# A change to a kernel

A Trainium2 kernel in Tile. Each change is traced through the code before it is run; then its result is given, and at the end why.

## The inputs

The reference program's inputs, by name, type and shape:

~~~text
x: float32 [32, 128, 2048]
cond_128: float32 [32, 128]
fside_S_0: float32 [128]
L0_cond_W0: float32 [128, 128]
L0_cond_b0: float32 [128]
L0_cond_W1: float32 [128, 128]
L0_cond_b1: float32 [128]
L0_cond_W2: float32 [128, 8]
L0_cond_b2: float32 [8]
L0_cond_weight: float32 [8, 128, 128, 1]
L0_cond_bias_k: float32 [8, 128]
L0_ffn_W: float32 [2048, 2048]
L0_ffn_bias: float32 [2048]
L0_ffn_A: float32 [16, 16, 2048]
L0_ffn_Bf: float32 [16, 2048, 16]
L0_ffn_coeffs: float32 [16]
L0_ffn_scales: float32 [16]
L1_cond_weight: float32 [128, 32, 9]
L1_cond_c_weight: float32 [128, 128]
L1_ffn_up: float32 [16, 128, 512]
L1_ffn_down: float32 [16, 512, 128]
L1_ffn_perm: int32 [2048]
~~~

## The kernel

This version passes the check below. Parts that the changes do not touch are left out, as marked.

~~~python
from contextlib import ExitStack
import concourse.bass as bass
import concourse.tile as tile
from concourse import mybir
from concourse.masks import make_identity
from concourse._compat import with_exitstack
FP = mybir.dt.float32
I32 = mybir.dt.int32
AF = mybir.ActivationFunctionType
ALU = mybir.AluOpType
AX = mybir.AxisListType
PSUM = bass.MemoryType.PSUM
DRAM = bass.MemoryType.DRAM
P = 128
B = 32
L = 2048
QW = 512
KEXP = 8
GR = 4
GC = 32
TAPS = 9
NPH = 4
NK = 4
NM = QW // NK
NQ = QW // 2
NCH = L // P
NH = 16
MC = 4
GB = 4
NG = B // GB
GT = GB * P
SLOTS = 24
SMALLS = (
    ("cond", B), ("W0", P), ("b0", 1), ("W1", P), ("b1", 1), ("W2", KEXP), ("b2", KEXP),
    ("bias_k", KEXP), ("cw", GR * P), ("fside", GR),
)
ROUNDS = ("P1", "P2", "P6", "P7", "P5", "P3", "P4")
THIRD = ("P2", "P6", "P7", "P5", "P3")
SKIP = (("P6", 3),)
@with_exitstack
def adaln_ffn_kernel(
    ctx: ExitStack,
    tc: tile.TileContext,
    x: bass.AP,
    xT: bass.AP,
    smalls: bass.AP,
    mixT: bass.AP,
    WT: bass.AP,
    fbias: bass.AP,
    A: bass.AP,
    BfT: bass.AP,
    coeffs: bass.AP,
    toep: bass.AP,
    ffw: bass.AP,
    perm: bass.AP,
    out: bass.AP,
):
    nc = tc.nc
    dram = ctx.enter_context(tc.tile_pool(name="dram", bufs=1, space=DRAM))
    const = ctx.enter_context(tc.tile_pool(name="const", bufs=1))
    agp = ctx.enter_context(tc.tile_pool(name="agp", bufs=2))
    big = ctx.enter_context(tc.tile_pool(name="big", bufs=SLOTS))
    psum = ctx.enter_context(tc.tile_pool(name="psum", bufs=1, space=PSUM))
    banks = [psum.tile([P, QW], FP, name=f"bank{i}", tag=f"bank{i}") for i in range(8)]
    def slot(name, shape=(P, L)):
        return big.tile(list(shape), FP, name=name, tag="s")
    def bank():
        return banks.pop(0)
    def done(*ps):
        banks.extend(ps)
    def halves(t):
        return [t[:, r * NQ : (r + 1) * NQ] for r in range(2)]
    def scratch(name, shape=(P, L)):
        return dram.tile(list(shape), FP, name=name, tag=name)
# ... lines 75 to 91 left out
    ident = const.tile([B, B], FP, name="ident", tag="ident")
    make_identity(nc, ident)
    mix = const.tile([P, KEXP, P], FP, name="mix", tag="mix")
    att_bc = const.tile([P, B * KEXP], FP, name="att_bc", tag="att_bc")
    aggb = const.tile([P, B], FP, name="aggb", tag="aggb")
    ctxb = const.tile([P, GR, B], FP, name="ctxb", tag="ctxb")
    ctx34 = const.tile([P, GR, B], FP, name="ctx34", tag="ctx34")
    pos = const.tile([P, NH], I32, name="pos", tag="pos")
    row = const.tile([P, NH], I32, name="row", tag="row")
    orow = const.tile([P, NG, NH], I32, name="orow", tag="orow")
    wsc = const.tile([P, 2], FP, name="wsc", tag="wsc")
    cs = const.tile([P, 4], FP, name="cs", tag="cs")
    a_sb = [slot(f"a_sb{h}", (P, 2, 2, 4, P)) for h in range(2)]
    bf_sb = [slot(f"bf_sb{h}", (P, 2, 2, QW)) for h in range(2)]
    def a_load(h, k0, k1):
        for ki in range(2):
            i0 = (2 * h + ki) * QW
            nc.sync.dma_start(
                a_sb[h][:, :, ki, k0:k1].rearrange("p c k i -> p c (k i)"),
                A[:, :, i0 + k0 * P : i0 + k1 * P],
            )
    def a_scale(h, k0, k1):
        for c in range(2):
            cols = a_sb[h][:, c, :, k0:k1]
            nc.vector.tensor_scalar(cols, cols, wsc[:, c : c + 1], None, ALU.mult)
    def b_load(h, q, o0=0, n=QW):
        i0 = (2 * h + q) * QW + o0
        nc.sync.dma_start(bf_sb[h][:, :, q, o0 : o0 + n], BfT[:, :, i0 : i0 + n])
    def warm_up():
        t = slot("warm", (P, QW))
        nc.vector.memset(t, 0.0)
        pw = bank()
        for _ in range(2):
            nc.tensor.matmul(pw, lhsT=t[:, 0:P], rhs=t, start=True, stop=True)
        done(pw)
    wsum = slot("wsum", (P, 2, 2, QW))
    def w_load(kh, oh, kc):
        t = slot(f"w_{kh}{oh}{kc}", (P, 2, 2, QW))
        nc.sync.dma_start(t.rearrange("p k o c -> p (k o c)"), WT[kh, oh, kc])
        return t
    def w_store(k, t):
        nc.gpsimd.dma_start(wb_d[k], t.rearrange("p k o c -> p (k o c)"))
    def w_make(k, t, between=lambda: None):
        kh, oh, kc = k
        for oi in range(2):
            for ki in range(2):
                pw = bank()
                n = QW // 2 if k == (0, 0, 0) and oi == 0 else QW
                for o0 in range(0, QW, n):
                    for c in range(2):
                        nc.tensor.matmul(
                            pw[:, o0 : o0 + n], lhsT=a_sb[kh][:, c, ki, kc],
                            rhs=bf_sb[oh][:, c, oi, o0 : o0 + n], start=(c == 0), stop=(c == 1),
                        )
                nc.vector.tensor_tensor(t[:, ki, oi], pw, t[:, ki, oi], ALU.add)
                done(pw)
                between()
        w_store(k, t)
    def a_combine(kh, tt):
        s = slot(f"sa_{kh}", (P, 4, 4, P))
        x11, x12, x21, x22 = (a_sb[kh][:, c, ki] for ki in range(2) for c in range(2))
        tt(s[:, 0], x21, x22, ALU.add)
        tt(s[:, 1], s[:, 0], x11, ALU.subtract)
        tt(s[:, 2], x11, x21, ALU.subtract)
        tt(s[:, 3], x12, s[:, 1], ALU.subtract)
        return {
            "P1": x11, "P2": x12, "P3": s[:, 3], "P4": x22,
            "P5": s[:, 0], "P6": s[:, 1], "P7": s[:, 2],
        }
    def b_combine(oh, tt):
# ... lines 162 to 165 left out
        ]
        def part():
            if parts:
                tt(*parts.pop(0), ALU.subtract)
        return part, {
            "P1": b11, "P2": b21, "P3": b22, "P4": t[:, 3],
            "P5": t[:, 0], "P6": t[:, 1], "P7": t[:, 2],
        }
    def w_make_two(ks, ts, sa, tb):
        pxs, pys, pzs = ([bank() for _ in ks] for _ in range(3))
        def product(n, ps, first, last, ki, oi):
            for (_, _, kc), p, t in zip(ks, ps, ts):
                nc.tensor.matmul(
                    p, lhsT=sa[n][:, kc], rhs=tb[n], start=first, stop=last, skip_group_check=True
                )
                nc.vector.tensor_tensor(t[:, ki, oi], p, t[:, ki, oi], ALU.add)
        product("P1", pxs, True, False, 0, 0)
        product("P2", pzs, True, True, 0, 0)
        done(*pzs)
        product("P6", pxs, False, False, 0, 1)
        product("P5", pys, True, False, 1, 1)
        product("P7", pxs, False, False, 1, 1)
        product("P3", pys, False, True, 0, 1)
        done(*pys)
        product("P4", pxs, False, True, 1, 0)
        done(*pxs)
        for k, t in zip(ks, ts):
            w_store(k, t)
    def row_sums(oh, t):
        for ki in range(2):
            nc.vector.tensor_tensor(wsum[:, oh], wsum[:, oh], t[:, ki], ALU.add)
    def inner_weights(name, ts, between=lambda kc: None):
        t1, t2, t4 = (slot(f"{name}_t{k}", (P, 4, QW)) for k in (1, 2, 4))
        tt = nc.gpsimd.tensor_tensor
        for kc, t in enumerate(ts):
            between(kc)
            b11, b12, b21, b22 = (t[:, ki, oi] for ki in range(2) for oi in range(2))
            tt(t1[:, kc], b12, b11, ALU.subtract)
            tt(t2[:, kc], b22, t1[:, kc], ALU.subtract)
            tt(t4[:, kc], b21, t2[:, kc], ALU.subtract)
        for t in ts:
            tt(t[:, 0, 1], t[:, 1, 1], t[:, 0, 1], ALU.subtract)
        return {
            "t4": t4,
            "P1": [t[:, 0, 0] for t in ts], "P2": [t[:, 1, 0] for t in ts],
            "P3": [t[:, 1, 1] for t in ts], "P7": [t[:, 0, 1] for t in ts],
            "P4": [t4[:, kc] for kc in range(4)], "P5": [t1[:, kc] for kc in range(4)],
            "P6": [t2[:, kc] for kc in range(4)],
        }
    def x_load(g, tp, kh):
        t = slot(f"xt_{g}{tp}{kh}", (P, 2, 2, QW))
        nc.sync.dma_start(t.rearrange("p k s c -> p (k s c)"), xT[g, tp, kh])
        return t
    def part_load(n, g, shape=(P, 2, 2, QW)):
        t = slot(f"{n}_{g}", shape)
        nc.sync.dma_start(t.rearrange("p k s c -> p (k s c)"), part_d[n, g])
        return t
    def part_store(n, g, t, eng=nc.gpsimd):
        eng.dma_start(part_d[n, g], t.rearrange("p k s c -> p (k s c)"))
    def pieces(out, a, b, op):
        for i in range(2):
            for j in range(2):
                nc.gpsimd.tensor_tensor(out[:, i, j], a[:, i, j], b[:, i, j], op)
    def x_loads(r, g):
        return {
            "P1": lambda: [x_load(g, 0, 0)],
            "P2": lambda: [x_load(g, 0, 1)],
            "P6": lambda: [x_load(g, 1, 0), x_load(g, 1, 1), x_load(g, 0, 0)],
            "P7": lambda: [part_load("s3", g)] if 1 < g < 6 else [x_load(g, 0, 0), x_load(g, 1, 0)],
            "P5": lambda: [part_load("s1", g)],
            "P4": lambda: [x_load(g, 1, 1)],
            "P3": lambda: [x_load(g, 0, 1), part_load("s2", g)],
        }[r]()
    def x_combine(r, g, ts):
        a = ts[0]
        tt = nc.gpsimd.tensor_tensor
        if r == "P6":
            b, c, a = ts
            pieces(b, b, c, ALU.add)
            part_store("s1", g, b)
            pieces(a, b, a, ALU.subtract)
            part_store("s2", g, a)
        elif len(ts) > 1:
            pieces(a, a, ts[1], ALU.subtract)
        xa[steps.index((r, g))] = a
        s = slot(f"s_{r}{g}", (P, 4, QW))
        a11, a12, a21, a22 = a[:, 0, 0], a[:, 1, 0], a[:, 0, 1], a[:, 1, 1]
        tt(s[:, 0], a21, a22, ALU.add)
        tt(s[:, 1], s[:, 0], a11, ALU.subtract)
        tt(s[:, 2], a11, a21, ALU.subtract)
        tt(s[:, 3], a12, s[:, 1], ALU.subtract)
        return {
            "P1": a11, "P2": a12, "P3": s[:, 3], "P4": a22,
            "P5": s[:, 0], "P6": s[:, 1], "P7": s[:, 2],
        }
    xa = {}
    SUMS = {
        "P1": (None, ("c00", "c01"), None),
        "P2": (None, ("c00",), ALU.add),
        "P6": (None, ("c01",), ALU.add),
        "P7": ("c01", ("c11", "c10"), None),
        "P5": (None, ("c01", "c11"), ALU.add),
        "P3": (None, ("c01",), ALU.add),
        "P4": ("c10", ("c10",), None),
    }
    def sum_store(r, g, acc):
        for n in SUMS[r][1]:
            if SUMS[r][2]:
                nc.gpsimd.dma_start(
                    part_d[n, g], acc.rearrange("p k s c -> p (k s c)"), accum_op=SUMS[r][2]
                )
            else:
                part_store(n, g, acc, nc.sync)
    def put(acc, fresh, si, oi, ps):
        to = acc[:, si, oi]
        if (si, oi) in fresh:
            nc.vector.tensor_tensor(to, ps, to, ALU.add)
        else:
            nc.scalar.copy(to, ps)
            fresh.update([(si, oi), (si, oi, 0), (si, oi, 1)])
    def begin(r, g, old):
        if old is not None:
            return old, {(si, oi, *h) for si in range(2) for oi in range(2) for h in ((), (0,), (1,))}
        return slot(f"m_{r}{g}", (P, 2, 2, QW)), set()
    def multiply(r, g, lhs, rhs, acc, between):
        px, py, pz = bank(), bank(), bank()
        acc, fresh = acc
        def add(si, oi, ps):
            put(acc, fresh, si, oi, ps)
        def product(k, ps, first, last):
            for kc in range(4):
                nc.tensor.matmul(
                    ps, lhsT=lhs[k][:, bass.ts(kc, P)], rhs=rhs[k][kc],
                    start=first and kc == 0, stop=last and kc == 3, skip_group_check=True,
                )
        product("P1", px, True, False)
        add(0, 0, px)
        between(0)
        product("P2", pz, True, True)
        add(0, 0, pz)
        done(pz)
        between(1)
        product("P6", px, False, False)
        add(0, 1, px)
        between(2)
        product("P5", py, True, False)
        add(1, 1, py)
        between(3)
        product("P7", px, False, False)
        add(1, 1, px)
        between(4)
        product("P3", py, False, True)
        add(0, 1, py)
        done(py)
        between(5)
        product("P4", px, False, True)
        add(1, 0, px)
        done(px)
        stores.append((r, g, acc))
    def third_weights(name, rhs):
        ops, quarters = [], []
        for i, k in enumerate(("P2", "P4")):
            t = slot(f"{name}_q{i}", (P, 4, 2, NQ))
            q = {"P1": [], "P2": [], "P3": [], "P4": [], "P5": [], "P6": [], "P7": []}
            for kc in range(2):
                (r11, r12), (r21, r22) = (halves(rhs[k][2 * h + kc]) for h in range(2))
                for n, r in zip(q, (r11, r21, r22, t[:, 3, kc], t[:, 0, kc], t[:, 1, kc], t[:, 2, kc])):
                    q[n].append(r)
                if i == 0:
                    tt = nc.gpsimd.tensor_tensor
                    tt(t[:, 0, kc], r12, r11, ALU.subtract)
                    tt(t[:, 1, kc], r22, t[:, 0, kc], ALU.subtract)
                    tt(t[:, 2, kc], r22, r12, ALU.subtract)
                    tt(t[:, 3, kc], r21, t[:, 1, kc], ALU.subtract)
            quarters.append(q)
        (r11, r12), (r21, r22) = (
            [rhs["t4"][:, 2 * h : 2 * h + 2, n * NQ : (n + 1) * NQ] for n in range(2)]
            for h in range(2)
        )
        ops = [
            (t[:, 0], r12, r11), (t[:, 1], r22, t[:, 0]), (t[:, 2], r22, r12), (t[:, 3], r21, t[:, 1])
        ]
        return quarters, ops
    def in_pair(r, g):
        return r in THIRD and (r, g // 2) not in SKIP
    def third_inputs(i, eng):
        (x11, x12), (x21, x22) = (
            [xa[n][:, 1, :, h * NQ : (h + 1) * NQ] for h in range(2)] for n in (i, i + 1)
        )
        tt = eng.tensor_tensor
        t = slot(f"sq_{i}", (P, 4, 2, NQ))
        tt(t[:, 0], x21, x22, ALU.add)
        tt(t[:, 1], t[:, 0], x11, ALU.subtract)
        tt(t[:, 2], x11, x21, ALU.subtract)
        tt(t[:, 3], x12, t[:, 1], ALU.subtract)
        return {
            "P1": x11, "P2": x12, "P3": t[:, 3], "P4": x22,
            "P5": t[:, 0], "P6": t[:, 1], "P7": t[:, 2],
        }
    def multiply_third(r, g, lhs, rhs, acc, between, quarters, sq):
        px, py = bank(), bank()
        acc, fresh = acc
        if sq:
            qx, qy, qz = bank(), bank(), bank()
            both = [held.pop(), (acc, fresh)]
        def add(si, oi, ps):
            put(acc, fresh, si, oi, ps)
        def product(k, ps, first, last):
            for kc in range(4):
                nc.tensor.matmul(
                    ps, lhsT=lhs[k][:, bass.ts(kc, P)], rhs=rhs[k][kc],
                    start=first and kc == 0, stop=last and kc == 3, skip_group_check=True,
                )
        def quarter(k, ps, first, last, *to):
            if not sq:
                return
            for i, out in enumerate(halves(ps)):
                for kc in range(2):
                    nc.tensor.matmul(
                        out, lhsT=sq[k][:, i, bass.ts(kc, P)], rhs=quarters[i][k][kc],
                        start=first and i == 0 and kc == 0, stop=last and i == 1 and kc == 1,
                        skip_group_check=True,
                    )
            for b, h in to:
                acc, fresh = both[b]
                part = acc[:, :, 0, h * NQ : (h + 1) * NQ]
                new = [si for si in range(2) if (si, 0, h) not in fresh]
                if not new:
                    nc.vector.tensor_tensor(
                        part, ps.rearrange("p (s n) -> p s n", s=2), part, ALU.add
                    )
                    continue
                for si, p in enumerate(halves(ps)):
                    if si in new:
                        nc.scalar.copy(part[:, si], p)
                        fresh.add((si, 0, h))
                    else:
                        nc.vector.tensor_tensor(part[:, si], p, part[:, si], ALU.add)
                if {(1, 0, 0), (1, 0, 1)} <= fresh:
                    fresh.add((1, 0))
        product("P1", px, True, False)
        add(0, 0, px)
        between(0)
        quarter("P1", qx if sq else None, True, False, (0, 0))
        quarter("P2", qz if sq else None, True, True, (0, 0))
        if sq:
            done(qz)
        product("P5", py, True, False)
        add(1, 1, py)
        between(1)
        quarter("P6", qx if sq else None, False, False, (0, 1))
        quarter("P5", qy if sq else None, True, False, (1, 1))
        product("P6", px, False, False)
        add(0, 1, px)
        between(2)
        quarter("P7", qx if sq else None, False, False, (1, 1))
        quarter("P3", qy if sq else None, False, True, (0, 1))
        if sq:
            done(qy)
        product("P3", py, False, True)
        add(0, 1, py)
        done(py)
        between(3)
        quarter("P4", qx if sq else None, False, True, (1, 0))
        if sq:
            done(qx)
        product("P7", px, False, True)
        add(1, 1, px)
        add(1, 0, px)
        done(px)
        between(4)
        between(5)
        if not sq:
            held.append((acc, fresh))
            return
        for b, (acc, _) in enumerate(both):
            stores.append((r, g - 1 + b, acc))
    held, stores = [], []
    def outer_weights(r, kc):
        def get(d):
            t = slot(f"wo_{r}{kc}", (P, 2, 2, QW))
            nc.sync.dma_start(t.rearrange("p k o c -> p (k o c)"), d)
            return t
        def w(kh, oh):
            return wb_d[kh, oh, kc]
        srcs = {
            "P6": [w(1, 1), w(0, 1), w(0, 0)],
            "P7": [t3_d[kc]],
            "P5": [w(0, 1), w(0, 0)],
            "P4": [w(1, 0), t2_d[kc]],
            "P3": [w(1, 1)],
        }[r]
        ts = [get(d) for d in srcs]
        def combine():
            def keep(d, t):
                nc.gpsimd.dma_start(d[kc], t.rearrange("p k o c -> p (k o c)"))
            if len(ts) > 1:
                pieces(ts[0], ts[0], ts[1], ALU.subtract)
            if len(ts) > 2:
                keep(t3_d, ts[0])
                pieces(ts[2], ts[0], ts[2], ALU.add)
                keep(t2_d, ts[2])
            return ts[-1 if len(ts) > 2 else 0]
        return combine
    ags = {}
    late, ins, pms, xgs, x1ts, va, vb, hts, open_ = {}, {}, {}, {}, {}, {}, {}, {}, {}
    def mixed_kernel(b, ks):
        if ks[0] == 0:
            ags[b] = agp.tile([P, P], FP, name=f"ags_{b}", tag="ag")
        ag = ags[b]
        for k in ks:
            att = att_bc[:, b * KEXP + k : b * KEXP + k + 1]
            if k == 0:
                nc.vector.tensor_scalar(ag, mix[:, 0], att, None, ALU.mult)
            else:
                nc.vector.scalar_tensor_tensor(ag, mix[:, k], att, ag, ALU.mult, ALU.add)
        if ks[-1] == KEXP - 1:
            nc.scalar.dma_start(ag_d[b // NCH][:, bass.ts(b % NCH, P)], ags.pop(b))
    def mix_loads(b):
        g, tp, s = b // GB, b % GB // 2, b % 2
        ag = agp.tile([P, P], FP, name=f"agl_{b}", tag="ag")
        nc.sync.dma_start(ag, ag_d[b // NCH][:, bass.ts(b % NCH, P)])
        u = slot(f"u_{b}", (P, NPH, QW))
        for oh in range(2):
# ... lines 490 to 496 left out
    def mix_bias(b):
        xt = ins[b][1]
        for f in range(NPH):
            nc.gpsimd.tensor_tensor(xt[:, f], xt[:, f], late["fb"][:, f], ALU.add)
    def mix_begin(b):
        pms[b] = [bank() for f in range(NPH)]
        for f, pm in enumerate(pms[b]):
            nc.scalar.mul(pm, late["w1"][:, f], aggb[:, b : b + 1])
    def mix_work(b):
        u, xt, ag = ins.pop(b)
        c, j = divmod(b, 2)
        if j == 0:
            xgs[c] = [slot(f"xg_{c}_{i}", (P, 2, 2, QW)) for i in range(2)]
        for f, pm in enumerate(pms.pop(b)):
            nc.tensor.matmul(
                pm, lhsT=ag, rhs=u[:, f], start=False, stop=True, skip_group_check=True
            )
            nc.vector.tensor_tensor(xt[:, f], pm, xt[:, f], ALU.add)
            done(pm)
            for i in range(2):
                nc.sync.dma_start(
                    xgs[c][i][f * GC : (f + 1) * GC, :, j], xt[i * 2 * GC : (i + 1) * 2 * GC, f]
                )
    def store(c, o, h, t):
        g, j = c // 2, c % 2
        nc.sync.dma_start(
            hx_d[g][:, o, j * 2 * P : (j + 1) * 2 * P].rearrange(
                "(p h s) t -> p h s t", h=2, s=2 * NM // GC
            )[:, h],
            t.rearrange("p k s j r c -> p (k s) (j r c)"),
        )
    def rows_tile(name):
        return slot(name, (P, 2, NM // GC, 2, GR, GC))
    def rows(t, k, i, v):
        for r in range(2):
            nc.vector.transpose(
                t[:, k, :, :, 2 * i + r].rearrange("p s j c -> p j s c"),
                v[:, r].rearrange("p j (s c) -> p j s c", c=GC),
            )
    def residual_rows(c, j, h):
# ... lines 537 to 546 left out
        if j == 1:
            store(c, 1, h, x1ts.pop((c, h)))
    def conv_inputs(c, i, part):
        xg = xgs[c][i].rearrange("p r j n -> p (r j) n")
        d = [xg[:, :, k * NM : (k + 1) * NM] for k in range(NK)]
        tt, stt = nc.vector.tensor_tensor, nc.vector.scalar_tensor_tensor
        low, high = xg[:, :, 0 : 2 * NM], xg[:, :, 2 * NM : 4 * NM]
        if i == 0 and part == 0:
            vb[c] = slot(f"vb_{c}", (P, 2, 2, 4 * NM))
        if part < 2:
            if part == 0:
                va[c, i] = slot(f"va_{c}{i}", (P, 4, 4 * NM))
            v = [va[c, i][:, q].rearrange("p (r m) -> p r m", r=4) for q in range(4)]
# ... lines 560 to 565 left out
            (o0, e0), (o1, e1) = ((t[:, :, 0:NM], t[:, :, NM : 2 * NM]) for t in oes)
            if part == 0:
                stt(oes[0], low, -4.0, high, ALU.mult, ALU.add)
                tt(v[0], e0, o0, ALU.add)
                tt(oes[1], high, low, ALU.subtract)
                stt(v[2], o1, 2.0, e1, ALU.mult, ALU.add)
            else:
                tt(v[1], e0, o0, ALU.subtract)
                stt(v[3], o1, -2.0, e1, ALU.mult, ALU.add)
        else:
            v0, v5 = (vb[c][:, i, q].rearrange("p (r m) -> p r m", r=4) for q in range(2))
            stt(v0, d[1], -5.0, d[3], ALU.mult, ALU.add)
# ... lines 578 to 580 left out
            stt(w5, d[0][:, :, 1:NM], 0.25, w5, ALU.mult, ALU.add)
    def conv_product(ps, k, i, v, first, last):
        for r, (out, rhs) in enumerate(zip(halves(ps), halves(v))):
            w = late["tw"][:, k - 1] if 1 <= k <= 4 else late["te"][:, k // 5]
            nc.tensor.matmul(
                out, lhsT=w[:, 2 * i + r], rhs=rhs,
                start=first and r == 0, stop=last and r == 1, skip_group_check=True,
            )
    def biased(out, ps, c, i, bias, scale):
        for r in range(2):
            for j in range(2):
                part = slice((2 * r + j) * NM, (2 * r + j + 1) * NM)
                b = 2 * c + j
                nc.scalar.activation(
                    out[:, part], ps[:, part], AF.Identity,
                    bias=bias[:, 2 * i + r, b : b + 1], scale=scale,
                )
    def conv_tile(c, i, name):
        return agp.tile([P, QW], FP, name=f"{name}_{c}{i}", tag=name, bufs=1)
    def conv_begin(c, i):
        px, py = bank(), bank()
        v = va[c, i]
        conv_product(px, 1, i, v[:, 0], True, False)
        conv_product(py, 3, i, v[:, 2], True, False)
        q, s = conv_tile(c, i, "cq"), conv_tile(c, i, "cs")
        biased(q, px, c, i, ctxb, 2.0)
        nc.scalar.mul(s, py, 2.0)
        open_[c, i] = px, py, q, s
    def conv_middle(c, i):
        px, py, q, s = open_[c, i]
        v = va[c, i]
        conv_product(px, 2, i, v[:, 1], False, False)
        conv_product(py, 4, i, v[:, 3], False, True)
        r = conv_tile(c, i, "cr")
        biased(r, py, c, i, ctxb, 2.0)
        nc.vector.tensor_tensor(q, q, px, ALU.subtract)
        nc.vector.tensor_tensor(s, s, py, ALU.subtract)
        nc.vector.tensor_tensor(v[:, 2], px, r, ALU.add)
        done(py)
        open_[c, i] = px, q, s, r
    def conv_end(c, i):
        px, q, s, r = open_.pop((c, i))
        y = va[c, i]
        pd = bank()
        conv_product(pd, 5, i, vb[c][:, i, 1], True, True)
        conv_product(px, 0, i, vb[c][:, i, 0], False, True)
        stt = nc.vector.scalar_tensor_tensor
        nc.vector.tensor_tensor(y[:, 1], q, s, ALU.add)
        stt(q, s, 4.0, q, ALU.mult, ALU.add)
        nc.vector.tensor_tensor(y[:, 3], pd, q, ALU.add)
        biased(y[:, 0], px, c, i, ctx34, 1.0)
        done(pd, px)
        stt(y[:, 0], r, 0.25, y[:, 0], ALU.mult, ALU.add)
    def conv_rows(c, i):
        if i == 0:
            hts[c] = [rows_tile(f"ht_{c}{h}") for h in range(2)]
        y = va.pop((c, i))
        for k in (1, 2, 3, 0):
            rows(hts[c][k // 2], k % 2, i, y[:, k].rearrange("p (r j m) -> p r j m", r=2, j=2))
        if i == 1:
            for h, t in enumerate(hts.pop(c)):
                store(c, 0, h, t)
    def stage(k, f):
        for c in range(B // 2):
            n = k - (8 * c - 21)
            if -2 <= n <= 9:
                f(c, n)
    def stage_first(c, n):
        if n in (-2, 1):
            mix_loads(2 * c + (n == 1))
        if n in (-1, 2):
            mix_bias(2 * c + (n == 2))
    def stage_second(c, n):
        if n in (6, 9):
            conv_middle(c, int(n == 9))
        if n in (5, 8):
            conv_inputs(c, int(n == 8), 1)
        if n in (0, 2):
            mix_begin(2 * c + n // 2)
    def stage_third(k):
        stage(k, third_products)
        stage(k, third_rest)
    def third_products(c, n):
        if n in (5, 8):
            conv_begin(c, int(n == 8))
        if n in (6, 9):
            conv_end(c, int(n == 9))
        if n in (0, 2):
            mix_work(2 * c + n // 2)
    def third_rest(c, n):
        if n in (6, 9):
            conv_rows(c, int(n == 9))
        if n == 3:
            residual_rows(c, 0, 0)
            residual_rows(c, 0, 1)
        if n in (4, 5, 7, 8):
            conv_inputs(c, int(n > 5), 2 * (n in (5, 8)))
        if n in (4, 5):
            residual_rows(c, 1, n - 4)
        if n == 8:
            xgs.pop(c)
    ws = []
    t_ring, gl_ring = [], []
    def rings():
        for i in range(3):
            t = slot(f"t_{i}", (P, 2, 2, GT))
            t_ring.extend(t[:, j] for j in range(2))
        for i in range(2):
            t = slot(f"gl_{i}", (P, MC, GT))
            gl_ring.extend(t[:, m] for m in range(MC))
    def gather(g, h, t):
        nc.gpsimd.indirect_dma_start(
            out=t.rearrange("p k t -> p (k t)"), out_offset=None,
            in_=hx_d[g].rearrange("l k t -> l (k t)"),
            in_offset=bass.IndirectOffsetOnAxis(ap=row[:, h : h + 1], axis=0),
        )
    def gather_two(k):
        for i in range(2):
            ts[k + i] = t_ring.pop(0)
            gather(*heads[k + i], ts[k + i])
    def ffn_up(g, h, t):
        gl = [gl_ring.pop(0) for m in range(MC)]
        w = ws[h // 2][:, h % 2]
        for m in range(MC):
            pu = bank()
            nc.tensor.matmul(
                pu, lhsT=w[:, m * P : (m + 1) * P], rhs=t[:, 0], start=True, stop=True
            )
            nc.scalar.activation(gl[m], pu, AF.Gelu)
            done(pu)
        return gl
    def ffn_down(g, h, gl, t):
        pd = bank()
        w = ws[h // 2][:, h % 2]
        for m in range(MC):
            nc.tensor.matmul(
                pd, lhsT=w[:, (MC + m) * P : (MC + m + 1) * P], rhs=gl[m],
                start=(m == 0), stop=(m == MC - 1),
            )
        gl_ring.extend(gl)
        nc.vector.tensor_tensor(t[:, 1], pd, t[:, 1], ALU.add)
        done(pd)
        nc.gpsimd.indirect_dma_start(
            out=out, out_offset=bass.IndirectOffsetOnAxis(ap=orow[:, g, h : h + 1], axis=0),
            in_=t[:, 1], in_offset=None,
        )
        t_ring.append(t)
    def pair(k):
        t = slot(f"ws{k}", (P, 2, 8 * P))
        nc.sync.dma_start(t.rearrange("p h w -> p (h w)"), ffw[k])
        ws.append(t)
    def late_loads():
        late["tw"] = slot("tw_l", (P, 4, GR, P))
        nc.sync.dma_start(late["tw"].rearrange("p k r c -> p (k r c)"), tw_d)
        late["w1"] = slot("w1", (P, NPH, QW))
        nc.sync.dma_start(late["w1"].rearrange("p f n -> p (f n)"), w1_d.to_broadcast([P, L]))
        late["fb"] = slot("fb", (P, NPH, QW))
        nc.sync.dma_start(
            late["fb"].rearrange("p f n -> p (f n)"), fbias.to_broadcast([P, L])
        )
    def small():
        sm = slot("small")
        used = [0]
        def take(rows, cols):
            used[0] += cols
            return sm[0:rows, used[0] - cols : used[0]]
        cond_s, w0, b0s, w1, b1s, w2, b2s, bk, cw, fb = (take(P, n) for _, n in SMALLS)
        nc.scalar.dma_start(sm[:, 0 : used[0]], smalls)
# ... lines 749 to 756 left out
        yield
        p0 = bank()
        nc.tensor.matmul(p0[:, :B], lhsT=w0, rhs=cond_s, start=True, stop=True)
        nc.scalar.activation(h0, p0[:, :B], AF.Gelu, bias=b0s)
        done(p0)
        yield
        p1 = bank()
        nc.tensor.matmul(p1[:, :B], lhsT=w1, rhs=h0, start=True, stop=True)
        nc.scalar.activation(h1, p1[:, :B], AF.Gelu, bias=b1s)
        done(p1)
        yield
        p2 = bank()
        nc.tensor.matmul(p2[:B, :KEXP], lhsT=h1, rhs=w2, start=True, stop=True)
        nc.vector.tensor_tensor(lg, p2[:B, :KEXP], b2s[0:B], ALU.add)
        done(p2)
        nc.vector.tensor_reduce(mx, lg, AX.X, ALU.max)
        nc.vector.tensor_scalar(lg, lg, mx, None, ALU.subtract)
        nc.scalar.activation(ex, lg, AF.Exp)
        nc.vector.tensor_reduce(su, ex, AX.X, ALU.add)
# ... lines 776 to 783 left out
        yield
        p3 = bank()
        nc.tensor.matmul(p3[:, : B * KEXP], lhsT=ones[0:B], rhs=adiag, start=True, stop=True)
        nc.vector.tensor_copy(att_bc, p3[:, : B * KEXP])
        done(p3)
        ab = att_bc.rearrange("p (b k) -> p b k", k=KEXP)
        nc.vector.tensor_scalar(aggb, ab[:, :, 0], bk[:, 0:1], None, ALU.mult)
# ... lines 791 to 794 left out
        for r in range(GR):
            p4 = bank()
            nc.tensor.matmul(
                p4[:, :B], lhsT=cw[:, r * P : (r + 1) * P], rhs=cond_s, start=True, stop=True
            )
            nc.vector.tensor_scalar(ctxb[:, r], p4[:, :B], fb[:, r : r + 1], None, ALU.add)
            done(p4)
        nc.vector.tensor_scalar(ctx34, ctxb, 0.75, None, ALU.mult)
        nc.vector.tensor_scalar(row, pos, 3, 9, ALU.bitwise_and, ALU.logical_shift_left)
# ... lines 804 to 816 left out
        col, line = take(GC, 4 * 16), take(GC, 4 * 16)
# ... lines 818 to 861 left out
        (kh, oh, kc) for kh, oh in ((0, 0), (0, 1), (1, 1), (1, 0)) for kc in range(4)
    ]
    steps = [(r, g) for r in ROUNDS for g in range(NG)]
    warm_up()
    nc.sync.dma_start(cs, coeffs)
# ... lines 867 to 882 left out
    nc.gpsimd.memset(wsum, 0.0)
    lhs, sa, tb = {}, {}, {}
    sa[0] = a_combine(0, nc.gpsimd.tensor_tensor)
    first = [wt.pop(k) for k in blocks[0:4]]
    part, tb[1] = b_combine(1, nc.vector.tensor_tensor)
    def make_first(kc):
        t = first[kc]
        if kc == 3:
            w_make(blocks[kc], t, part)
        else:
            w_make(blocks[kc], t)
        made.append(blocks[kc])
        if kc == 2:
            lhs[0] = x_combine(*steps[0], xs.pop(0))
        nc.gpsimd.tensor_tensor(wsum[:, 0, 1], wsum[:, 0, 1], t[:, 0, 1], ALU.add)
    rhs = inner_weights("P1", first, make_first)
    a_load(1, 0, 4)
    unsummed, unsummed_first = [], list(first)
    olds, sums = {}, {}
    chain = small()
    nxt, waiting, ts = {}, {}, {}
    heads = [(g, h) for g in range(NG) for h in range(NH)]
    def olds_load(i):
        r, g = steps[i]
        olds[i] = SUMS[r][0] and part_load(SUMS[r][0], g)
    def store_sums():
        for what in stores:
            sum_store(*what)
        stores.clear()
    def sum_begin(i):
        sums[i] = begin(*steps[i], olds.pop(i))
    for i, (r, g) in enumerate(steps):
        ri = i // NG
        last_round = ri + 1 == len(ROUNDS)
        if i == 0:
            olds_load(0)
        sum_begin(i)
        if i + 1 < len(steps):
            if i + 1 not in xs:
                xs[i + 1] = x_loads(*steps[i + 1])
            if not last_round:
                lhs[i + 1] = x_combine(*steps[i + 1], xs.pop(i + 1))
                if r in THIRD and g == 0:
                    quarters, quarter_ops = third_weights(r, rhs)
                if in_pair(r, g) and g % 2 == 0 and g > 0 and r != "P6":
                    sq = third_inputs(i, nc.gpsimd)
        if i + 1 < len(steps) and not last_round:
            olds_load(i + 1)
        ahead = i + 2 < len(steps) and ri > 0 and not last_round
        if ahead and steps[i + 2][0] != "P6":
            xs[i + 2] = x_loads(*steps[i + 2])
        store_sums()
        if g == NG - (1 if ri else 2) and ri < len(ROUNDS) - 1:
            nxt = inner_weights(ROUNDS[ri + 1], [nxt[kc] for kc in range(4)])
        if ri == 0:
            ks = blocks[4 + 2 * g : 6 + 2 * g]
            if ks:
                two = [wt.pop(k) for k in ks]
                w_make_two(ks, two, sa[ks[0][0]], tb[ks[0][1]])
                made.extend(ks)
                if g == 1:
                    a_scale(1, 0, 4)
                    sa[1] = a_combine(1, nc.gpsimd.tensor_tensor)
                if g == 3:
                    part, tb[0] = b_combine(0, nc.gpsimd.tensor_tensor)
                    for _ in range(4):
                        part()
                for k, t in zip(ks, two):
                    unsummed.append((k[1], t))
                    if k[:2] == (1, 0):
                        nxt[k[2]] = t
        elif ri + 1 < len(ROUNDS):
            for k, combine in waiting.items():
                nxt[k] = combine()
            waiting = {}
            if 2 <= g < 6:
                waiting[g - 2] = outer_weights(ROUNDS[ri + 1], g - 2)
        if last_round and g == 0:
            late_loads()
        if last_round and g == 2:
            late["te"] = mix.rearrange("p (k r) c -> p k r c", k=2)
            nc.sync.dma_start(mix.rearrange("p k c -> p (k c)"), te_d)
        k0 = 3 * (g - NG)
        if last_round:
            stage(k0, stage_first)
        def between(j):
            b = (ri - 1) * (NG - 2) + g + 1 if ri > 0 else g - (NG - 2)
            if (g in range(1, NG - 1) if ri > 0 else g >= NG - 2) and b < B and j < KEXP // 2:
                mixed_kernel(b, (2 * j, 2 * j + 1))
            if ri == 0 and j == 2:
                for k in blocks[6 + 2 * g : 8 + 2 * g]:
                    wt[k] = w_load(*k)
            if r in THIRD and j < 4 and quarter_ops:
                nc.vector.tensor_tensor(*quarter_ops.pop(0), ALU.subtract)
            if j == 3 and ahead and steps[i + 2][0] == "P6":
                xs[i + 2] = x_loads(*steps[i + 2])
            if ri == 0 and j in (1, 3) and unsummed:
                row_sums(*unsummed.pop())
            if ri == 0 and j == 5 and unsummed_first:
                t = unsummed_first.pop(0)
                tt = nc.vector.tensor_tensor
                tt(wsum[:, 0, 0], wsum[:, 0, 0], t[:, 0, 0], ALU.add)
                tt(wsum[:, 0], wsum[:, 0], t[:, 1], ALU.add)
            if last_round:
                if j == 3 and i + 1 < len(steps):
                    lhs[i + 1] = x_combine(*steps[i + 1], xs.pop(i + 1))
                    olds_load(i + 1)
                if j in (2, 4):
                    stage(k0 + j // 2, stage_first)
                if j % 2:
                    stage_third(k0 + j // 2)
                else:
                    stage(k0 + j // 2, stage_second)
        if ri == 0 and 1 < g < 6:
            other = x_load(g, 1, 0)
        if in_pair(r, g):
            multiply_third(
                r, g, lhs.pop(i), rhs, sums.pop(i), between, quarters, sq if g % 2 else None
            )
        else:
            multiply(r, g, lhs.pop(i), rhs, sums.pop(i), between)
        if ri == 0 and 1 < g < 6:
            pieces(other, xa[i], other, ALU.subtract)
            part_store("s3", g, other)
        xa.pop(i - 1, None)
        if in_pair(r, g) and g % 2 == 0 and (g == 0 or r == "P6"):
            sq = third_inputs(i, nc.vector)
        if last_round:
            store_sums()
        next(chain, None)
        if i > 5:
            next(chain, None)
        if last_round and g >= 6:
            pair(g - 6)
        if last_round and g == 7:
            rings()
            gather_two(0)
        if g == NG - 1 and ri + 1 < len(ROUNDS):
            rhs = nxt
            nxt = {}
    before = None
    for k, (g, h) in enumerate(heads):
        if k % 2 == 0 and k + 2 < len(heads):
            gather_two(k + 2)
        stage(k, stage_first)
        if k % 2 == 0 and k // 2 + 2 < NH // 2:
            pair(k // 2 + 2)
        t = ts.pop(k)
        gl = ffn_up(g, h, t)
        stage(k, stage_second)
        if before is not None:
            ffn_down(*before)
        stage_third(k)
        before = (g, h, gl, t)
    ffn_down(*before)
def kernel(**inputs):
    import numpy as np
    import concourse.bacc as bacc
    from concourse.bass_utils import run_bass_kernel_spmd
    a = {k: np.asarray(v) for k, v in inputs.items()}
    order = np.arange(L).reshape(NM, NK, NPH).transpose(2, 1, 0).ravel()
# ... lines 1044 to 1052 left out
    WT = a["L0_ffn_W"].T[:, order].reshape(2, 2, 4, P, 2, 2, QW)
# ... lines 1054 to 1057 left out
    smalls = {
# ... lines 1059 to 1064 left out
        "b2": np.tile(a["L0_cond_b2"], (P, 1)),
        "bias_k": a["L0_cond_bias_k"].T[chan],
        "cw": np.tile(cw1, (1, 1, NPH, 1)),
        "fside": np.tile(a["fside_S_0"].reshape(GR, GC).T, (NPH, 1)),
# ... lines 1069 to 1084 left out
    }
    nc = bacc.Bacc("TRN2", target_bir_lowering=False, num_devices=1)
    arrays, args = {}, []
    for name, v in laid.items():
        v = np.ascontiguousarray(v)
        arrays[f"in_{name}"] = v
        args.append(
            nc.dram_tensor(f"in_{name}", v.shape, mybir.dt.from_np(v.dtype), kind="ExternalInput").ap()
        )
    args.append(nc.dram_tensor("out_0", (NG * L, GT), FP, kind="ExternalOutput").ap())
# ... lines 1095 to 1097 left out
    o = r.results[0]["out_0"].reshape(NG, L, GB, P)
    return np.ascontiguousarray(o.transpose(0, 2, 3, 1)).reshape(B, P, L)
~~~

## The check

Each version is built for the chip and then run in the instruction-level simulator with its race detector on. The run must end, and the outputs must be finite and agree with the reference within bounds. A version can fail by a data race, a semaphore race, a deadlock, NaN or inf, wrong values, a read of memory that it has not written, or a refusal by the build. The simulator fills memory that was never written with NaN and refuses most reads of bytes that still belong to an earlier tile. Tile gives a tile its slot at its first write; tiles of one tag take their slots in the order in which the code first writes them, while other ready work may be reordered; a deadlock over slots is found when the kernel is built.

## Change 1, to the kernel above

~~~diff
--- before.py
+++ after.py
@@ -36,6 +36,7 @@
 )
 ROUNDS = ("P1", "P2", "P6", "P7", "P5", "P3", "P4")
 THIRD = ("P2", "P6", "P7", "P5", "P3")
+WIDE = {"P6": 3, "P7": 3, "P5": 3, "P3": 3}
 SKIP = (("P6", 3),)
 @with_exitstack
 def adaln_ffn_kernel(
@@ -252,13 +253,14 @@
         a11, a12, a21, a22 = a[:, 0, 0], a[:, 1, 0], a[:, 0, 1], a[:, 1, 1]
         tt(s[:, 0], a21, a22, ALU.add)
         tt(s[:, 1], s[:, 0], a11, ALU.subtract)
-        tt(s[:, 2], a11, a21, ALU.subtract)
-        tt(s[:, 3], a12, s[:, 1], ALU.subtract)
+        tt(s[:, 3], a11, a21, ALU.subtract)
+        tt(s[:, 2], a12, s[:, 1], ALU.subtract)
+        xb[steps.index((r, g))] = s
         return {
-            "P1": a11, "P2": a12, "P3": s[:, 3], "P4": a22,
-            "P5": s[:, 0], "P6": s[:, 1], "P7": s[:, 2],
+            "P1": a11, "P2": a12, "P3": s[:, 2], "P4": a22,
+            "P5": s[:, 0], "P6": s[:, 1], "P7": s[:, 3],
         }
-    xa = {}
+    xa, xb = {}, {}
     SUMS = {
         "P1": (None, ("c00", "c01"), None),
         "P2": (None, ("c00",), ALU.add),
@@ -345,12 +347,31 @@
         ops = [
             (t[:, 0], r12, r11), (t[:, 1], r22, t[:, 0]), (t[:, 2], r22, r12), (t[:, 3], r21, t[:, 1])
         ]
-        return quarters, ops
+        wide, wide_ops = [], []
+        for i, k in enumerate(("P3", "P7") if name in WIDE else ()):
+            t = slot(f"{name}_q{i + 2}", (P, 4, 2, NQ))
+            q = {"P1": [], "P2": [], "P3": [], "P4": [], "P5": [], "P6": [], "P7": []}
+            for kc in range(2):
+                (r11, r12), (r21, r22) = (halves(rhs[k][2 * h + kc]) for h in range(2))
+                for n, r in zip(q, (r11, r21, r22, t[:, 3, kc], t[:, 0, kc], t[:, 1, kc], t[:, 2, kc])):
+                    q[n].append(r)
+                wide_ops += [
+                    (t[:, 0, kc], r12, r11), (t[:, 1, kc], r22, t[:, 0, kc]),
+                    (t[:, 2, kc], r22, r12), (t[:, 3, kc], r21, t[:, 1, kc]),
+                ]
+            wide.append(q)
+        return quarters, ops, wide, wide_ops
     def in_pair(r, g):
         return r in THIRD and (r, g // 2) not in SKIP
-    def third_inputs(i, eng):
+    def in_wide(r, g):
+        return g // 2 < WIDE.get(r, 0)
+    def third_inputs(i, eng, of=None):
         (x11, x12), (x21, x22) = (
-            [xa[n][:, 1, :, h * NQ : (h + 1) * NQ] for h in range(2)] for n in (i, i + 1)
+            [
+                (xb[n][:, 2:4] if of else xa[n][:, 1])[:, :, h * NQ : (h + 1) * NQ]
+                for h in range(2)
+            ]
+            for n in (i, i + 1)
         )
         tt = eng.tensor_tensor
         t = slot(f"sq_{i}", (P, 4, 2, NQ))
@@ -438,6 +459,65 @@
         if not sq:
             held.append((acc, fresh))
             return
+        for b, (acc, _) in enumerate(both):
+            stores.append((r, g - 1 + b, acc))
+    def multiply_wide(r, g, lhs, rhs, acc, between, quarters, sq):
+        px, py = bank(), bank()
+        acc, fresh = acc
+        own = acc, fresh
+        def product(k, ps, first, last):
+            for kc in range(4):
+                nc.tensor.matmul(
+                    ps, lhsT=lhs[k][:, bass.ts(kc, P)], rhs=rhs[k][kc],
+                    start=first and kc == 0, stop=last and kc == 3, skip_group_check=True,
+                )
+        product("P1", px, True, False)
+        put(acc, fresh, 0, 0, px)
+        product("P5", py, True, True)
+        put(acc, fresh, 1, 1, py)
+        put(acc, fresh, 0, 1, py)
+        done(py)
+        product("P6", px, False, True)
+        put(acc, fresh, 1, 0, px)
+        put(acc, fresh, 1, 1, px)
+        put(acc, fresh, 0, 1, px)
+        done(px)
+        between(0)
+        between(1)
+        if g % 2 == 0:
+            for j in range(2, 6):
+                between(j)
+            held.append(own)
+            return
+        both = [held.pop(), own]
+        chains = [[bank() for _ in range(3)] for _ in range(2)]
+        turns = (
+            ("P1", 0, True, False, ((0, 0),)), ("P2", 2, True, True, ((0, 0),)),
+            ("P6", 0, False, False, ((0, 1),)), ("P5", 1, True, False, ((1, 1),)),
+            ("P7", 0, False, False, ((1, 1),)), ("P3", 1, False, True, ((0, 1),)),
+            ("P4", 0, False, True, ((1, 0),)),
+        )
+        for n, (k, c, first, last, to) in enumerate(turns):
+            for two in range(2):
+                ps = chains[two][c]
+                for i, out in enumerate(halves(ps)):
+                    for kc in range(2):
+                        nc.tensor.matmul(
+                            out, lhsT=sq[two][k][:, i, bass.ts(kc, P)], rhs=quarters[two][i][k][kc],
+                            start=first and i == 0 and kc == 0, stop=last and i == 1 and kc == 1,
+                            skip_group_check=True,
+                        )
+                both_ps = ps.rearrange("p (s n) -> p s n", s=2)
+                for b, h in to:
+                    cols = slice(h * NQ, (h + 1) * NQ)
+                    part = both[b][0][:, :, two, cols]
+                    nc.vector.tensor_tensor(part, both_ps, part, ALU.add)
+                    if two:
+                        part = both[b][0][:, 1, 0, cols]
+                        nc.vector.tensor_tensor(part, both_ps[:, 1], part, ALU.add)
+            if n in (1, 2, 4, 5):
+                between((0, 2, 3, 0, 4, 5)[n])
+        done(*chains[0], *chains[1])
         for b, (acc, _) in enumerate(both):
             stores.append((r, g - 1 + b, acc))
     held, stores = [], []
@@ -923,7 +1003,7 @@
             if not last_round:
                 lhs[i + 1] = x_combine(*steps[i + 1], xs.pop(i + 1))
                 if r in THIRD and g == 0:
-                    quarters, quarter_ops = third_weights(r, rhs)
+                    quarters, quarter_ops, wide, wide_ops = third_weights(r, rhs)
                 if in_pair(r, g) and g % 2 == 0 and g > 0 and r != "P6":
                     sq = third_inputs(i, nc.gpsimd)
         if i + 1 < len(steps) and not last_round:
@@ -974,6 +1054,9 @@
                     wt[k] = w_load(*k)
             if r in THIRD and j < 4 and quarter_ops:
                 nc.vector.tensor_tensor(*quarter_ops.pop(0), ALU.subtract)
+            for _ in range(3):
+                if r in WIDE and wide_ops:
+                    nc.vector.tensor_tensor(*wide_ops.pop(0), ALU.subtract)
             if j == 3 and ahead and steps[i + 2][0] == "P6":
                 xs[i + 2] = x_loads(*steps[i + 2])
             if ri == 0 and j in (1, 3) and unsummed:
@@ -995,7 +1078,11 @@
                     stage(k0 + j // 2, stage_second)
         if ri == 0 and 1 < g < 6:
             other = x_load(g, 1, 0)
-        if in_pair(r, g):
+        if in_wide(r, g):
+            multiply_wide(
+                r, g, lhs.pop(i), rhs, sums.pop(i), between, (quarters, wide), g % 2 and (sq, sq2)
+            )
+        elif in_pair(r, g):
             multiply_third(
                 r, g, lhs.pop(i), rhs, sums.pop(i), between, quarters, sq if g % 2 else None
             )
@@ -1005,8 +1092,11 @@
             pieces(other, xa[i], other, ALU.subtract)
             part_store("s3", g, other)
         xa.pop(i - 1, None)
+        xb.pop(i - 1, None)
         if in_pair(r, g) and g % 2 == 0 and (g == 0 or r == "P6"):
             sq = third_inputs(i, nc.vector)
+        if in_wide(r, g) and g % 2 == 0:
+            sq2 = third_inputs(i, nc.vector, True)
         if last_round:
             store_sums()
         next(chain, None)
~~~

### Trace

1. The diff, hunk by hunk.
- `WIDE`: rounds P6, P7, P5, P3, with limit 3.
- `x_combine`: slices 2 and 3 of `s` swap roles; `s` is kept in `xb`.
- `third_weights`: two more tag "s" tiles, `_q2` and `_q3`; `wide` and 16 deferred `wide_ops`.
- `in_wide`; `third_inputs(of)` reads `xb[n][:, 2:4]`.
- `multiply_wide`: banks px, py and six chain banks; writes both accumulators.
- Loop: unpacking, three `wide_ops` per `between`, dispatch, `xb.pop`, `sq2`.

2. The swap. `s[:, 3]` = a11−a21 is returned as "P7" and `s[:, 2]` = a12−s1 as "P3". Apart from `xb`, every user goes through the dict, so the values are unchanged. `xb[n][:, 2:4]` has shape [P, 2, QW], with index 0 = P3 and index 1 = P7. This matches `("P3", "P7")` in `wide`. At step i, `x_combine(steps[i+1])` has written `xb[i+1]`, and `xb.pop(i - 1)` leaves entries i and i+1 for `sq2`.

3. Dispatch. `g // 2 < 3` gives g = 0..5 wide. g = 6, 7 go to `multiply_third`, or to `multiply` for P6 through SKIP. `sq` is set at even g as before. For g = 2 and 4 outside P6 it is set before the multiply, and the even step gets `g % 2 and ...` = 0. `held` is pushed at even g and popped at odd g. In P2, `wide_ops` is [] and `r in WIDE` is false; in P1 the `and` stops before the name is looked up.

4. Are the `wide` operands written before they are read? Step g=0 calls `between(0)` to `between(5)`: 18 pops are available for 16 ops. The four `quarter_ops` pop at j = 0..3. The first read is at g=1. Within a kc the order is t0, t1 (reads t0), t2, t3 (reads t1), and `pop(0)` keeps it.

5. First writes of a fresh accumulator (P6, P5, P3). `put` copies (0,0) from px, (1,1) and (0,1) from py, and (1,0) from px after P6. All four blocks are therefore written before the chain adds read `part`. For P7 `begin` marks all as fresh, and `put` adds onto the loaded "c01".

6. Values against `multiply`. There:
- c00 = P1+P2
- c01 = P1+P6+P5+P3
- c11 = P5+P1+P6+P7
- c10 = P1+P6+P7+P4

The wide dense part gives c00 = P1, c01 = P5+(P1+P6), c11 = P5+(P1+P6), c10 = P1+P6. Chain two=0 adds into `[:, :, 0, cols]`: the P2 half to c00 and the P4 half to c10. Chain two=1 adds into `[:, :, 1, cols]`: P3 to c01 and P7 to c11. The `if two` line adds the P7 half to `[:, 1, 0, cols]`, which is c10. All four sums are complete. `turns` repeats the products, banks and (b, h) targets of the `quarter` calls. The contraction split h·NQ + kc·P matches `rhs[k][2 * h + kc]`.

7. PSUM flags. `start` is set only at i=0, kc=0. The Trainium skill, "PSUM — Partial Sum Buffer", states that such a matmul clears the written-bits of the whole bank, so the second half overwrites at kc=0 and later turns accumulate. Each VectorE add has one PSUM input, `both_ps`, and writes SBUF.

8. Bank count. px and py are returned before `chains` takes 6 of 8. The `between` work of these rounds (`mixed_kernel`, loads, subtractions) takes no bank. `done(*chains[0], *chains[1])` returns all six before `next(chain)`. `between((0, 2, 3, 0, 4, 5)[n])` for n = 1, 2, 4, 5 gives j = 2, 3, 4, 5, so every j runs once.

9. Do tag "s" tiles exceed `SLOTS = 24`? A tile holds a slot from its first write to its last access. Step (P6, 5) is counted at the point where the matmuls of `multiply_wide` are still to come:
- rhs: four weight tiles, t1, t2, t4 = 7, read through g=7 by `multiply`
- q0, q1, q2, q3 = 4, read by this step's chains
- `sq_20` twice (sq, sq2) = 2
- `m_P64` and `m_P65` = 2
- step 5 `a` and `s` = 2, read by the dense products
- step 6 `a` and `s` = 2
- next weights kc 0, 1, 2 = 3
- `outer_weights("P7", 3)`, one tile = 1

The sum is 23. `x_combine` for step 6 takes three tiles, and b and c free once their combine and store end.

10. The later writes of that step. `between(3)` calls `x_loads(P6, 7)`, three tiles, after turn n=2. By then the step 5 `a` and `s` are free, since `sq2` read them at step 4 and the dense products are done. That gives 21+3 = 24, which fits exactly. q, sq and sq2 free without any further slot, so no cycle forms here. `wsum` and the "small" tile are further holders only if lines 804–861 still read them; those lines are left out.

11. Step (P7, 5), where the next round is P5 and each `outer_weights` loads two tiles. Order of first writes and live count:
- rhs 7, q 4, sq and sq2 2 = 13
- accumulators `olds` 4 and 5 = 15
- step 5 `a`, `s` = 17
- step 6 `a`, `s` = 19; its second x tile frees after `pieces`
- weights kc 0, 1 = 21, and kc 2 with both tiles until `combine` = 23
- `olds_load(6)` = 24

Then `xs[7]` loads two tiles and `outer_weights` two more, all written in code before the multiply.

12. Can those four writes wait until slots free? The odd step writes no new tag "s" tile in `multiply_wide`, because the P7 accumulators are already loaded. The step 5 `a` and `s` free after the dense products, kc 2's second tile after `combine`, and q2, q3, sq, sq2 after the chains. None of this depends on the waiting loads, so long as other ready work may be reordered, which the check allows. No cycle is certain here.

13. Step (P5, 5), with a fresh accumulator. `m_P55` is first written inside the multiply, after the loads in tag order. Live before it:
- rhs 7, q 4, sq pair 2, `m_P54` 1 = 14
- step 5 pair and step 6 pair = 18
- `xs[7]` one tile = 19
- P3 weights, four single tiles = 23

`m_P55` is number 24 and fits.

14. Step (P3, 5), next round P4 with two-tile weight loads. The count is 14 + 4 = 18, `xs[7]` two tiles = 20, weights kc 0, 1, 2 = 23 after combining, and kc 3 two tiles = 25, with `m_P35` as 26. `olds_load(6)` loads nothing for P3. `t4` is counted: "P4" is read by `quarter_ops` at g=0 only, and no later P3 step reads it, since all are wide or third. The tiles of t[:, 1, 0] stay live through P1. So rhs is 6, giving 24 before `m_P35`, which is number 25.

15. What frees without `m_P35`? The step 5 `a` is last read by product P1, which precedes the first `put` and needs only a bank; `sq` read it earlier. Its slot then serves `m_P35` as number 24. The same t4 relief lowers steps 11 and 13 by one. The count closes with no margin, provided the left-out holders are gone by P3.

16. Weighing. Values, flags and first writes close at steps 4–7. The riskiest point is the slot for `m_P35` at step (P3, 5), which is freed by `product("P1", px, True, False)` finishing its read of `a`. A deadlock at build is possible with so thin a margin but does not follow from the printed lines. The forecast is a pass.

Verdict before the run: it passes the check (chance of passing: 62 in 100).

### Result

The version deadlocked.

~~~text
DeadlockException: Deadlock detected!
Tile m_P65_2164 (needed by I-2186, InstTensorCopy from kernel.py::286) is waiting for a slot of tag 's' of pool 'big' (bufs=24); all of that tag's slots are held by P6_q0_1712, P6_q1_1721, P6_q2_1722, P6_q3_1723, P6_t1_1608, P6_t2_1609, P6_t4_1610, m_P64_2100, s_P64_1982, s_P65_2111, s_P66_2175, sq_20_2154, sq_20_2159, wo_P60_1220, wo_P61_1285, wo_P62_1392, wo_P63_1452, wo_P70_1925, wo_P71_1987, wo_P72_2118, wo_P73_2180, xt_400_1959, xt_500_2054, xt_600_2152.
If the tiles on a line above must be live at the same time, raise bufs= for their tag or give some of them another tag.
  line 1185, in kernel: with tile.TileContext(nc) as tc:
~~~

## Trying a fix

At step (P6, 5) `m_P65` is the 25th tile. The 24 holders are 7 weight tiles, 4 `_q`, two `sq_20`, `m_P64`, four `wo_P7` tiles, and `xt_400`, `s_P64`, `xt_500`, `s_P65`, `xt_600`, `s_P66`. `third_inputs` returns x11, x12 and x22 as views, so the chains still read step 4's and step 5's tiles; `xb` with `sq2` set this off. The chains add into `m_P65`, so none can free first. By the same count `m_P55` is number 26, and P3 passes 24 with `xs[i + 2]` before `m_P35`. A repair must keep optional loads out of the odd wide step's front. Deferring `outer_weights` and, outside P6, `xs[i + 2]` retains every wide product.

~~~diff
--- before.py
+++ after.py
@@ -1010,5 +1010,5 @@
             olds_load(i + 1)
         ahead = i + 2 < len(steps) and ri > 0 and not last_round
-        if ahead and steps[i + 2][0] != "P6":
+        if ahead and steps[i + 2][0] != "P6" and not (in_wide(r, g) and g % 2):
             xs[i + 2] = x_loads(*steps[i + 2])
         store_sums()
@@ -1036,5 +1036,5 @@
                 nxt[k] = combine()
             waiting = {}
-            if 2 <= g < 6:
+            if 2 <= g < 6 and not (in_wide(r, g) and g % 2):
                 waiting[g - 2] = outer_weights(ROUNDS[ri + 1], g - 2)
         if last_round and g == 0:
@@ -1094,4 +1094,6 @@
         xa.pop(i - 1, None)
         xb.pop(i - 1, None)
+        if in_wide(r, g) and g in (3, 5):
+            waiting[g - 2] = outer_weights(ROUNDS[ri + 1], g - 2)
         if in_pair(r, g) and g % 2 == 0 and (g == 0 or r == "P6"):
             sq = third_inputs(i, nc.vector)
~~~

Without `wo_P73` ahead of it, `m_P65` is number 24. At (P5, 5) and (P3, 5) the count is 7 + 4 + 2 + 1 + 4 + 2 + 3 = 23, so `m_P55` and `m_P35` also fit. The next step loads a missing `xs` entry itself and still combines `waiting` before `inner_weights`. P7's accumulators are loaded earlier, so its chains can free slots. The margin is zero, and wrong values could still be hidden; a pass is likely. Chance of passing: 83 in 100.

The patched version passed the check.

The run confirms that the patched order builds and passes; nothing was run on a chip. The patch cures the fault, giving up early loads at odd wide steps, by count without need in P7, at g = 1, and at g = 3 of P6 and P5. At (P3, 3) the early loads would make `m_P33` number 26 in code order. At (P6, 5) only the `outer_weights` hunks act. No run tested the `xs` hunk alone. The reason given for "so none can free first" is false: turns P1 and P2 list `((0, 0),)`, so they add only into `m_P64`. "must" is too strong: a lower `WIDE` limit also lowers the count.

## Why change 1 failed

The build's rule decides: a tile gets its slot at its first write, here `nc.scalar.copy(to, ps)` in `put`. `product("P6", px, False, True)` waits for that copy to read `px`, and the turns follow in code. Turns P1 and P2 could free step 4's pair; likely the build does not move them ahead. Before the change this accumulator was the 21st tile: q2, q3, `sq2` and the longer life of step 4's `s` did not exist.

On a chip. The build stops while the instructions are being ordered, so no program exists and nothing reaches a chip.

The trace in hindsight. Step 9 counted the right step but left out step 4's `a` and `s`; its 23 should be 25. Step 10 gives the assumption: "since `sq2` read them at step 4 and the dense products are done". Steps 10 and 12 are therefore false in freeing step 5's pair after the dense products, and step 15 in freeing its `a` after product P1; turn P4 reads the pair last, through `x22`. Step 10's "so no cycle forms here" is false as well. Step 11 omits step 4's pair too, but P7 needs no new slot inside the multiply.

Step 13 omits the same pair, which makes its number 24 into 26. Step 14 starts from the same 14 + 4 and so omits the pair too. It is also false in freeing `t4` after g=0, and step 15 in carrying that relief to steps 11 and 13: `quarters[1]` holds `r11`, `r21` and `r22` of `rhs["P4"]`, views of `t4` that the later odd steps read. With both corrections the loads of step 14 already pass 24 slots before `m_P35`, so step 15's closing count is false. Step 16 names `m_P35` as the riskiest point, but the build stopped three rounds earlier, at `m_P65`. The rounds P5 and P3 were not reached by the failing run; the patched version keeps them wide and defers those loads.

To carry over. When a change adds tiles to a tag with a fixed number of slots, follow every view that a helper returns to its last reader before counting its source tile as free. Then count the live tiles at each first write that later work depends on.
